# A change to a kernel

A Trainium2 kernel in raw Bass. Each change is traced through the code before it is run; then its result is given, and at the end why.

## The inputs

From the reference program:

~~~python
kernel_name = 'mk_dlrm_tower_d1_rec_r8_6da897'
~~~

The reference program's inputs, by name, type and shape:

~~~text
dense_ctx: float32 [2048, 16]
ids: int32 [2048, 39]
tbl_0: float32 [125000, 16]
tbl_1: float32 [125000, 16]
tbl_2: float32 [1250, 16]
tbl_3: float32 [125000, 16]
tbl_4: float32 [1000, 16]
tbl_5: float32 [1250, 16]
tbl_6: float32 [12500, 16]
tbl_7: float32 [1000, 16]
tbl_8: float32 [1000, 16]
tbl_9: float32 [125000, 16]
tbl_10: float32 [1250, 16]
tbl_11: float32 [1250, 16]
tbl_12: float32 [12500, 16]
tbl_13: float32 [1000, 16]
tbl_14: float32 [12500, 16]
tbl_15: float32 [1000, 16]
tbl_16: float32 [125000, 16]
tbl_17: float32 [125000, 16]
tbl_18: float32 [12500, 16]
tbl_19: float32 [12500, 16]
tbl_20: float32 [125000, 16]
tbl_21: float32 [1000, 16]
tbl_22: float32 [12500, 16]
tbl_23: float32 [12500, 16]
tbl_24: float32 [125000, 16]
tbl_25: float32 [12500, 16]
tbl_26: float32 [12500, 16]
tbl_27: float32 [12500, 16]
tbl_28: float32 [1250, 16]
tbl_29: float32 [12500, 16]
tbl_30: float32 [1000, 16]
tbl_31: float32 [1250, 16]
tbl_32: float32 [12500, 16]
tbl_33: float32 [1250, 16]
tbl_34: float32 [1000, 16]
tbl_35: float32 [12500, 16]
tbl_36: float32 [1000, 16]
tbl_37: float32 [1000, 16]
tbl_38: float32 [125000, 16]
W_top1: float32 [272, 512]
b_top1: float32 [512]
W_top2: float32 [512, 256]
b_top2: float32 [256]
W_top3: float32 [256, 1]
L0_rec_w0: float32 [39, 39, 128]
L0_rec_w1: float32 [39, 64, 128]
L0_rec_w2: float32 [39, 64, 128]
L0_rec_b0: float32 [128]
L0_rec_b1: float32 [128]
L0_rec_b2: float32 [128]
~~~

## The kernel

This version passes the check below.

~~~python
from contextlib import ExitStack
import concourse.bass as bass
from concourse import mybir
P = 128
B = 2048
F = 39
D = 16
S = 128
HALF = S // 2
BT = B // P
LANES = 4
Q = D // LANES
CHUNK = LANES * P
CHUNKS = BT * Q
ROT = 3
ROWS0 = ROT * F
ROTATIONS = list(range((F + 1) // 2))
T0 = -(-len(ROTATIONS) // ROT)
ROWS = F + ROT * T0
T1 = (F + 1) // 2
I0 = (T0 + 1) // 2
TILES0 = [tuple(range(2 * j, min(2 * j + 2, T0))) for j in range(I0)]
I1 = T1 // 2
PRODS = 8
HIS = 6
LOS = 4
SPREAD_PLACE = 5
TRANSPOSE_PLACE = 17
STACK_PLACE = 18
ROT_PLACE = 21
DIRECT1_PLACE = 0
RELU2_PLACE = 3
MAPS1_PLACE = 5
DIRECT0_PLACE = 6
GATHER_PLACE = 2
SUM_PLACE = 7
QUARTERS = [range(F * i // 4, F * (i + 1) // 4) for i in range(4)]
LAG = 4
H1 = 512
H2 = 256
DENSE = 16
M1 = H1 // P
M2 = H2 // P
NB = 512
BLOCKS = B // NB
ALU = mybir.AluOpType
ACT = mybir.ActivationFunctionType
F32 = mybir.dt.float32
I32 = mybir.dt.int32
F32R = mybir.dt.float32r
WHOLE, V, G = "whole", "V", "G"
KINDS1 = [V, G, WHOLE, G, V, G, WHOLE, G, V, WHOLE]
KINDS2 = [V, G, WHOLE, G, V, WHOLE, G, G, V, G]
MID = "TT0T000"
HEAD2 = I1 - MID.count("T")
LAYER1 = [(1, j, kind) for j, kind in enumerate(KINDS1)]
LAYER0 = [(0, j, WHOLE) for j in range(I0)]
LAYER2 = [(2, j, kind) for j, kind in enumerate(KINDS2)]
HEAD, TAIL = LAYER2[:HEAD2], LAYER2[HEAD2:]
MIDDLE = [(TAIL if x == "T" else LAYER0)[MID[:i].count(x)] for i, x in enumerate(MID)]
ITEMS = LAYER1 + MIDDLE + HEAD
FIRST_ITEMS = LAYER1 + LAYER0 + HEAD
LAST_ITEMS = LAYER1 + TAIL + HEAD + TAIL
TWICE = len(TAIL)
def count(items, kinds):
    return sum(kind in kinds for _, _, kind in items)
NI = len(ITEMS)
NS = count(ITEMS, (V, G))
STORED = (WHOLE, G)
NP = count(ITEMS, STORED)
WHOLE1, WHOLE2 = ([j for _, j, kind in layer if kind == WHOLE] for layer in (LAYER1, LAYER2))
SPLIT1, SPLIT2 = ([j for _, j, kind in layer if kind != WHOLE] for layer in (LAYER1, LAYER2))
ALL = (WHOLE, V, G)
assert Q % 2 == 0 and NP * Q % PRODS == 0 and NS * Q % HIS == 0 and NS * Q % LOS == 0 and len(TAIL) == 3
assert 2 * H1 <= len(SPLIT1) * 2 * S and M1 * H2 <= len(SPLIT2) * 2 * S
def wait_past(eng, sem, value):
    if not isinstance(value, int) or value > 0:
        eng.wait_ge(sem, value)
def before(c, kinds=ALL):
    start = count(LAYER0, kinds)
    if isinstance(c, int) and c == 0:
        return start
    return start + count(FIRST_ITEMS, kinds) + count(ITEMS, kinds) * (c - 1)
def items_of(c):
    if isinstance(c, int):
        return LAYER0 if c < 0 else FIRST_ITEMS if c == 0 else LAST_ITEMS if c == CHUNKS - 1 else ITEMS
    return ITEMS
def upto(c, k, kinds=ALL):
    own = count(items_of(c)[:k + 1], kinds)
    return own if isinstance(c, int) and c < 0 else before(c, kinds) + own
def at(c, layer, j, late=False):
    where = [k for k, item in enumerate(items_of(c)) if item[:2] == (layer, j)]
    return where[-1 if late else 0]
def place(items, k):
    return k - len(TAIL) if items is FIRST_ITEMS else k
def back(c, k, n, kinds=ALL):
    while True:
        for i in range(k - 1, -1, -1):
            n -= items_of(c)[i][2] in kinds
            if n == 0:
                return c, i
        if isinstance(c, int) and c < 0:
            return None
        c, k = c - 1, len(items_of(c - 1))
def dlrm_tower(nc, tables, ids, dense_t, ident, w0a, w0b, w1_whole, w2_whole, w_split, cin_bias, wt1, bt1,
               wt2, bt2, wt3, x0rows, logits, out):
    with ExitStack() as ctx:
        def sb(name, shape, dt=F32):
            return ctx.enter_context(nc.sbuf_tensor(name, shape, dt))
        def ps(name, shape, dt=F32):
            return ctx.enter_context(nc.psum_tensor(name, shape, dt))
        def sem(name):
            return ctx.enter_context(nc.semaphore(name))
        ident_sb = sb("ident_sb", [P, P])
        w0_sb = sb("w0_sb", [P, T0, S])
        w1_sb = sb("w1_sb", [P, 2 * len(WHOLE1), S])
        w2_sb = sb("w2_sb", [P, 2 * len(WHOLE2), S])
        w_hi = sb("w_hi", [P, NS, 2, S], F32R)
        w_lo = sb("w_lo", [P, NS, 2, S], F32R)
        cb_sb = sb("cb_sb", [P, 3])
        wt3_sb = sb("wt3_sb", [P, M2])
        bt1_sb = sb("bt1_sb", [P, M1])
        bt2_sb = sb("bt2_sb", [P, M2])
        ids_sb = sb("ids_sb", [P, F], I32)
        emb = sb("emb", [P, F, D])
        emb_rot = sb("emb_rot", [P, D, ROWS0])
        x0stack = sb("x0stack", [ROWS0, CHUNK])
        x0rot = sb("x0rot", [P, T0, CHUNK])
        x0rep = sb("x0rep", [P, TWICE + I1, 2, CHUNK])
        prod = sb("prod", [P, PRODS, 2, CHUNK])
        hi = sb("hi", [P, HIS, 2, CHUNK], F32R)
        lo = sb("lo", [P, LOS, 2, CHUNK], F32R)
        direct = sb("direct", [P, 2, 2, CHUNK])
        lanesum = sb("lanesum", [P, 2, CHUNK // 2])
        logit = sb("logit", [P, 2, P])
        ps_v = ps("ps_v", [P, 2, CHUNK])
        maps1 = ps("maps1", [P, CHUNK])
        maps2 = ps("maps2", [P, CHUNK])
        ps_z0 = ps("ps_z0", [P, CHUNK])
        ps_z1 = ps("ps_z1", [P, CHUNK])
        ps_z2 = ps("ps_z2", [P, CHUNK])
        ps_x = ps("ps_x", [P, CHUNK])
        stage0 = prod[:, 0:2, :, :].rearrange("p a b n -> p (a b n)")[:, 0:2 * T0 * S] \
            .rearrange("p (a g m) -> p a g m", a=2, m=S)
        stage = x0rep[:, 0:5, :, :].rearrange("p a b n -> p (a b n)")[:, 0:NS * 2 * S] \
            .rearrange("p (k g m) -> p k g m", g=2, m=S)
        once = x0rep[:, I1 - TWICE:I1, :, :].rearrange("p a b n -> p (a b n)")
        dense_sb = once[0:DENSE, 0:B]
        wt1_sb = once[:, B:B + 2 * H1].rearrange("p (k m) -> p k m", k=2)
        wt2_sb = x0rot[:, 0:2, :].rearrange("p a n -> p (a n)").rearrange("p (k m) -> p k m", k=M1)
        wt1d_sb = x0rot[0:DENSE, 2, 0:H1]
        all_logits = x0rep[:, 3:I1 - TWICE, :, :].rearrange("p a b n -> p (a b n)") \
            .rearrange("p (k n) -> p k n", k=2)
        hidden = x0rep[:, 0:3, :, :].rearrange("p a b n -> p (a b) n")
        y_sb = direct[0:1, :, :, :].rearrange("p a b n -> p (a b n)")
        w1_hi, w1_lo = (w[:, 0:2 * H1 // (2 * S), :, :].rearrange("p k g m -> p (k g m)")
                        .rearrange("p (k m) -> p k m", k=2) for w in (w_hi, w_lo))
        w2_hi, w2_lo = (w[:, NS - M1 * H2 // (2 * S):, :, :].rearrange("p k g m -> p (k g m)")
                        .rearrange("p (k m) -> p k m", k=M1) for w in (w_hi, w_lo))
        logit_hi, logit_lo = hi[:, 0, :, :], lo[:, 0, :, :]
        hidden_hi, hidden_lo = (x[:, 2:4, :, :].rearrange("p a b n -> p (a b) n") for x in (hi, lo))
        ps_h1 = (ps_v[:, 0, :], ps_v[:, 1, :], maps1[:, :], maps2[:, :])
        s_ids = [sem(f"s_ids{i}") for i in range(4)]
        s_cin_w = sem("s_cin_w")
        s_mlp_c = sem("s_mlp_c")
        s_mlp_w = sem("s_mlp_w")
        s_spill = sem("s_spill")
        s_reload = sem("s_reload")
        s_store = sem("s_store")
        s_rot_start = sem("s_rot_start")
        s_rot = sem("s_rot")
        s_rep = [sem(f"s_rep{j}") for j in range(I1)]
        s_gather = [sem(f"s_gather{i}") for i in range(4)]
        s_w0 = sem("s_w0")
        s_whi = sem("s_whi")
        s_wlo = sem("s_wlo")
        s_spread = sem("s_spread")
        s_xt = sem("s_xt")
        s_stack = sem("s_stack")
        s_prod = sem("s_prod")
        s_hi = sem("s_hi")
        s_lov = sem("s_lov")
        s_log = sem("s_log")
        s_used = sem("s_used")
        s_maps1 = sem("s_maps1")
        s_maps2 = sem("s_maps2")
        s_direct0 = sem("s_direct0")
        s_direct1 = sem("s_direct1")
        s_direct2 = sem("s_direct2")
        s_add = sem("s_add")
        s_sum = sem("s_sum")
        s_h1 = sem("s_h1")
        s_h1r = sem("s_h1r")
        s_h1_lo = sem("s_h1_lo")
        s_mlp_hi = sem("s_mlp_hi")
        s_mlp_lo = sem("s_mlp_lo")
        s_logit_hi = sem("s_logit_hi")
        s_logit_lo = sem("s_logit_lo")
        s_h2 = sem("s_h2")
        s_h2r = sem("s_h2r")
        s_y = sem("s_y")
        s_yc = sem("s_yc")
        s_out = sem("s_out")
        CIN_LOADS = 7
        ADDS = 2 * Q
        block = ctx.enter_context(nc.Block())
        def pair(parity, j):
            return x0rep[:, j + (TWICE if parity and j >= HEAD2 else 0), :, :]
        def wait_lo(eng, c, k):
            kind = items_of(c)[k][2]
            eng.wait_ge(s_lov if kind == V else s_log, upto(c, k, (kind,)))
        def wait_split_free(eng, c, k, buffers):
            past = back(c, k, buffers, (V, G))
            if past:
                eng.wait_ge(s_used, upto(*past))
        def slot_of(q, c, k, kinds, buffers):
            own = count(items_of(c)[:k], kinds)
            if isinstance(c, int) and c < 0:
                return own
            return (before(c if isinstance(c, int) and c == 0 else Q + q, kinds) + own) % buffers
        def split_slot(q, c, k, buffers):
            return slot_of(q, c, k, (V, G), buffers)
        def product_of(q, c, k):
            if items_of(c)[k][2] == V:
                return ps_v[:, :, :]
            return prod[:, slot_of(q, c, k, STORED, PRODS), :, :]
        def make_lo(eng, op, c, q, k, done):
            eng.wait_ge(s_hi, upto(c, k, (V, G)))
            wait_split_free(eng, c, k, LOS)
            op(lo[:, split_slot(q, c, k, LOS), :, :], product_of(q, c, k),
               hi[:, split_slot(q, c, k, HIS), :, :].bitcast(F32),
               ALU.subtract).then_inc(done, 1)
        def store_rows(eng, n, parity):
            eng.wait_ge(s_stack, n + 1)
            eng.nop(nofuse=True)
            if not isinstance(n, int) or n > 1:
                eng.wait_ge(s_prod, upto(n - 2, I1 - 1))
                eng.nop(nofuse=True)
            for at_row, rows in ((0, F), (F, ROWS - F)):
                eng.dma_start(x0rows[parity, at_row:at_row + rows, :], x0stack[0:rows, :]).then_inc(s_store, 16)
        def rotations(eng, n, parity):
            eng.wait_ge(s_store, 32 * (n + 1))
            eng.nop(nofuse=True)
            if not isinstance(n, int) or n > 0:
                c = n - 2
                eng.wait_ge(s_prod, upto(c, at(c, 0, I0 - 1)))
                eng.nop(nofuse=True)
            start = isinstance(n, int) and n == 0
            groups = ((0, 2, s_rot_start), (2, T0 - 2, s_rot)) if start else ((0, T0, s_rot),)
            for first, tiles, landed in groups:
                for i in range(ROT):
                    rows = x0rows[parity, T0 * i + first:T0 * i + first + 1, :]
                    rows = bass.AP(rows.tensor, rows.offset, [[CHUNK, F], [1, tiles * CHUNK]])
                    eng.dma_start(x0rot[F * i:F * (i + 1), first:first + tiles, :].rearrange("p a n -> p (a n)"),
                                  rows).then_inc(landed, 16)
        @block.sync
        def _(sp):
            def replicate(n, parity):
                c = n - 1
                for j in list(range(HEAD2, I1)) + list(range(HEAD2)):
                    if (not isinstance(n, int) or n > 0) and (2, j) in [x[:2] for x in items_of(c)]:
                        sp.wait_ge(s_prod, upto(c, at(c, 2, j)))
                        sp.nop(nofuse=True)
                    for i in range(2):
                        rows = x0rows[parity, 4 * j + 2 * i:4 * j + 2 * i + 1, :]
                        rows = bass.AP(rows.tensor, rows.offset, [[0, HALF], [1, 2 * CHUNK]])
                        sp.dma_start(pair(parity, j)[HALF * i:HALF * (i + 1), :, :].rearrange("p b n -> p (b n)"),
                                     rows).then_inc(s_rep[j], 16)
            def spill(t):
                sp.wait_ge(s_add, ADDS * (t + 1))
                sp.nop(nofuse=True)
                sp.dma_start(logits[:, :, bass.ds(P * t, P)], logit[:, :, :]).then_inc(s_spill, 16)
            def load_ids(t, i):
                first, fields = QUARTERS[i][0], len(QUARTERS[i])
                if not isinstance(t, int) or t > 0:
                    sp.wait_ge(s_gather[i], 16 * fields * t)
                    sp.nop(nofuse=True)
                sp.dma_start(ids_sb[:, first:first + fields],
                             ids[bass.ds(t, 1), :, first:first + fields].rearrange("o p f -> (o p) f")) \
                    .then_inc(s_ids[i], 16)
            def step(t, q):
                c = Q * t + q
                replicate(c + 1, (q + 1) % 2)
            for i in range(4):
                load_ids(0, i)
            for dst, src in ((stage, w_split.rearrange("p (k g) m -> p k g m", g=2)),
                             (stage0[:, 0, :, :], w0a), (stage0[:, 1, :, :], w0b),
                             (ident_sb[:, :], ident), (w1_sb[:, :, :], w1_whole),
                             (w2_sb[:, :, :], w2_whole), (cb_sb[:, :], cin_bias)):
                sp.dma_start(dst, src).then_inc(s_cin_w, 16)
            for dst, src in ((wt3_sb[:, :], wt3), (bt1_sb[:, :], bt1), (bt2_sb[:, :], bt2)):
                sp.dma_start(dst, src).then_inc(s_mlp_c, 16)
            for i in range(4):
                load_ids(1, i)
            sp.wait_ge(s_wlo, 1)
            store_rows(sp, 0, 0)
            rotations(sp, 0, 0)
            replicate(0, 0)
            store_rows(sp, 1, 1)
            rotations(sp, 1, 1)
            step(0, 0)
            load_ids(2, 0)
            load_ids(2, 1)
            step(0, 1)
            load_ids(2, 2)
            with sp.Fori(0, BT - 2) as t:
                step(t, 2)
                load_ids(t + 2, 3)
                step(t, 3)
                load_ids(t + 3, 0)
                step(t + 1, 0)
                load_ids(t + 3, 1)
                spill(t)
                step(t + 1, 1)
                load_ids(t + 3, 2)
            for q in range(2, Q):
                step(BT - 2, q)
            step(BT - 1, 0)
            spill(BT - 2)
            for q in range(1, Q - 1):
                step(BT - 1, q)
            end = CHUNKS - 1
            sp.wait_ge(s_prod, upto(end, at(end, 2, I1 - 1)))
            sp.dma_start(dense_sb, dense_t).then_inc(s_mlp_w, 16)
            sp.dma_start(wt1_sb, wt1[0:2 * P, :].rearrange("(k p) m -> p k m", p=P)).then_inc(s_mlp_w, 16)
            sp.dma_start(wt1d_sb, wt1[2 * P:, :]).then_inc(s_mlp_w, 16)
            sp.dma_start(wt2_sb, wt2.rearrange("(k p) m -> p k m", p=P)).then_inc(s_mlp_w, 16)
            sp.wait_ge(s_spill, 16 * (BT - 1))
            sp.wait_ge(s_prod, upto(end, at(end, 2, HEAD2 - 1)))
            sp.dma_start(all_logits[:, :, 0:P * (BT - 1)], logits[:, :, 0:P * (BT - 1)]).then_inc(s_reload, 16)
            sp.wait_ge(s_yc, BLOCKS)
            sp.dma_start(out.rearrange("b o -> o b"), y_sb).then_inc(s_out, 16)
            sp.wait_ge(s_out, 16)
        @block.gpsimd
        def _(pool):
            def gather(i, fields):
                for f in fields:
                    pool.indirect_dma_start(
                        emb[:, f, :], None, tables[f][:, :],
                        bass.IndirectOffsetOnAxis(ap=ids_sb[:, f:f + 1], axis=0)).then_inc(s_gather[i], 16)
            def lane_sums(t, q):
                c, half = Q * t + q, CHUNK // 2
                r = direct[:, q % 2, :, :]
                pool.wait_ge(s_direct0, c + 1)
                pool.wait_ge(s_direct1, c + 1)
                pool.wait_ge(s_direct2, c + 1)
                done = ADDS * t + (2 * q - 1 if q else 0)
                wait_past(pool, s_add, done)
                if q == 0:
                    pool.tensor_tensor(lanesum[:, :, :], r[:, :, 0:half], r[:, :, half:], ALU.add) \
                        .then_inc(s_add, 1)
                    pool.wait_ge(s_add, done + 1)
                else:
                    pool.tensor_tensor(lanesum[:, :, :], lanesum[:, :, :], r[:, :, 0:half], ALU.add) \
                        .then_inc(s_add, 1)
                    pool.wait_ge(s_add, done + 1)
                    pool.tensor_tensor(lanesum[:, :, :], lanesum[:, :, :], r[:, :, half:], ALU.add) \
                        .then_inc(s_add, 1)
                    pool.wait_ge(s_add, done + 2)
                pool.sem_inc(s_sum, 1)
                if q == Q - 1:
                    last = isinstance(t, int) and t == BT - 1
                    if last:
                        pool.wait_ge(s_prod, upto(c, at(c, 2, HEAD2 - 1)))
                    else:
                        wait_past(pool, s_spill, 16 * t)
                    pool.tensor_tensor(all_logits[:, :, P * t:] if last else logit[:, :, :],
                                       lanesum[:, :, 0:P], lanesum[:, :, P:half], ALU.add).then_inc(s_add, 1)
            def step(t, q, tile=None, i=None):
                c = Q * t + q
                items = items_of(c)
                mine = [k for k, (_, _, kind) in enumerate(items) if kind == G]
                start, summed = GATHER_PLACE if q == 2 else 0, SUM_PLACE
                fields = list(QUARTERS[i]) if tile is not None else []
                for n, k in enumerate(mine):
                    if n == summed and (not isinstance(c, int) or c > 0):
                        lane_sums(*((t, q - 1) if q else (t - 1, Q - 1)))
                    if n == start and fields:
                        pool.wait_ge(s_ids[i], 16 * (tile + 1))
                        pool.nop(nofuse=True)
                        pool.wait_ge(s_spread, ROT * tile)
                        pool.nop(nofuse=True)
                    make_lo(pool, pool.tensor_tensor, c, q, k, s_log)
                    if n >= start and fields:
                        take = -(-len(fields) // (len(mine) - n))
                        gather(i, fields[:take])
                        fields = fields[take:]
                assert not fields
            for i in range(4):
                pool.wait_ge(s_ids[i], 16)
                gather(i, QUARTERS[i])
            pool.wait_ge(s_spread, ROT)
            for i in range(2):
                pool.wait_ge(s_ids[i], 32)
                gather(i, QUARTERS[i])
            step(0, 0, 1, 2)
            step(0, 1, 1, 3)
            with pool.Fori(0, BT - 2) as t:
                step(t, 2, t + 2, 0)
                step(t, 3, t + 2, 1)
                step(t + 1, 0, t + 2, 2)
                step(t + 1, 1, t + 2, 3)
            step(BT - 2, 2)
            step(BT - 2, 3)
            for q in range(Q - 1):
                step(BT - 1, q)
            step(BT - 1, Q - 1)
            lane_sums(BT - 1, Q - 1)
        @block.vector
        def _(dve):
            def wait_prod_free(c, k):
                if items_of(c)[k][2] == V:
                    past = back(c, k, 1, (V,))
                    if past:
                        wait_lo(dve, *past)
                    return
                past = back(c, k, PRODS, STORED)
                if past is None:
                    return
                if items_of(past[0])[past[1]][2] == WHOLE:
                    dve.wait_ge(s_used, upto(*past))
                else:
                    wait_lo(dve, *past)
            def twice(x):
                return x[:, None, :].broadcast_to([P, 2, CHUNK])
            def rotate(n, j, out):
                if j == 0:
                    dve.wait_ge(s_xt, n + 1)
                start = isinstance(n, int) and n == 0
                if start and j == 0:
                    dve.wait_ge(s_rot_start, 16 * ROT)
                if j == (1 if start else 0):
                    dve.wait_ge(s_rot, 16 * ROT * (n + 1))
                tiles = len(TILES0[j])
                nc.vector.tensor_tensor(out[0:ROWS0, 0:tiles, :],
                                        ps_x[0:ROWS0, None, :].broadcast_to([ROWS0, tiles, CHUNK]),
                                        x0rot[0:ROWS0, 2 * j:2 * j + tiles, :], ALU.mult).then_inc(s_prod, 1)
            def product(c, q, k):
                layer, j, _ = items_of(c)[k]
                out = product_of(q, c, k)
                wait_prod_free(c, k)
                if layer == 0:
                    rotate(c + 1, j, out)
                    return
                chunk, parity, maps, made = c, q % 2, maps1, s_maps1
                if layer == 2:
                    maps, made = maps2, s_maps2
                    if j >= HEAD2 and k < at(c, 2, 0):
                        chunk, parity = c - 1, (q + 1) % 2
                if j == 0:
                    dve.wait_ge(made, 2 * (c + 1))
                dve.wait_ge(s_rep[j], 32 * (chunk + 1))
                nc.vector.tensor_tensor(out, pair(parity, j), twice(maps), ALU.mult) \
                    .then_inc(s_prod, 1)
            def step(t, q, late):
                c = Q * t + q
                items = items_of(c)
                for k, (layer, j, kind) in enumerate(items):
                    waits = items is LAST_ITEMS and (layer, j) == (2, 0)
                    while late and (late[0][3] <= k or waits or kind == V):
                        ago, q1, k1, _ = late.pop(0)
                        make_lo(dve, nc.vector.tensor_tensor, c - ago, q1, k1, s_lov)
                    product(c, q, k)
                    if kind == V:
                        late.append((0, q, k, k + LAG))
                return [(ago + 1, q1, k1, due - len(items)) for ago, q1, k1, due in late]
            dve.wait_ge(s_cin_w, 16 * CIN_LOADS)
            nc.vector.tensor_tensor(w0_sb[:, :, :], stage0[:, 0, :, :], stage0[:, 1, :, :], ALU.add) \
                .then_inc(s_w0, 1)
            dve.wait_ge(s_whi, 1)
            nc.vector.tensor_tensor(w_lo[:, :, :, :], stage, w_hi[:, :, :, :].bitcast(F32),
                                    ALU.subtract).then_inc(s_wlo, 1)
            dve.wait_ge(s_w0, 1)
            for j in range(I0):
                rotate(0, j, product_of(0, -1, j))
            late = []
            for q in range(Q):
                late = step(0, q, late)
            with dve.Fori(1, BT - 1) as t:
                for q in range(Q):
                    late = step(t, q, late)
            for q in range(Q):
                late = step(BT - 1, q, late)
            end = CHUNKS - 1
            for _, q, k, _ in late:
                make_lo(dve, nc.vector.tensor_tensor, end, q, k, s_lov)
            def subtract(dst, x, x_hi, done):
                nc.vector.tensor_tensor(dst, x, x_hi.bitcast(F32), ALU.subtract).then_inc(done, 1)
            dve.wait_ge(s_mlp_hi, 1)
            subtract(w1_lo, wt1_sb, w1_hi, s_mlp_lo)
            dve.wait_ge(s_mlp_hi, 2)
            subtract(w2_lo, wt2_sb, w2_hi, s_mlp_lo)
            def mlp(n):
                wait_past(dve, s_h2, M2 * n)
                for m in range(M1):
                    dve.wait_ge(s_h1r, 2 * (M1 * n + m + 1))
                    subtract(hidden_lo[:, m, :], hidden[:, m, :], hidden_hi[:, m, :], s_h1_lo)
                if not isinstance(n, int) or n < BLOCKS - 1:
                    dve.wait_ge(s_logit_hi, n + 1)
                    subtract(logit_lo, all_logits[:, :, bass.ds(NB * n + NB, NB)], logit_hi, s_logit_lo)
            mlp(0)
            with dve.Fori(1, BLOCKS - 1) as n:
                mlp(n)
            mlp(BLOCKS - 1)
        @block.scalar
        def _(act):
            def spread(t):
                for i in range(4):
                    act.wait_ge(s_gather[i], 16 * len(QUARTERS[i]) * (t + 1))
                wait_past(act, s_xt, Q * t)
                for i in range(ROT):
                    nc.scalar.activation(emb_rot[:, :, F * i:F * (i + 1)].rearrange("p d f -> p f d"),
                                         emb[:, :, :], ACT.Copy).then_inc(s_spread, 1)
            def stack_copy(n):
                act.wait_ge(s_xt, n + 1)
                wait_past(act, s_store, 32 * n)
                nc.scalar.activation(x0stack[:, :], ps_x[0:ROWS0, :], ACT.Copy).then_inc(s_stack, 1)
            def relu_maps(z, layer, rows, maps, contracted, done):
                act.wait_ge(s_used, contracted)
                for half in (0, HALF):
                    nc.scalar.activation(maps[half:half + HALF, :], z[rows:rows + HALF, :], ACT.Relu,
                                         bias=cb_sb[rows:rows + HALF, layer:layer + 1]).then_inc(done, 1)
            def relu_direct(z, layer, rows, parity, done):
                nc.scalar.activation(direct[rows:rows + HALF, parity, 0, :], z[rows:rows + HALF, :], ACT.Relu,
                                     bias=cb_sb[rows:rows + HALF, layer:layer + 1]).then_inc(done, 1)
            def relu2(c, parity, contracted):
                act.wait_ge(s_used, contracted)
                nc.scalar.activation(direct[:, parity, 1, :], ps_z2[:, :], ACT.Relu,
                                     bias=cb_sb[:, 2:3]).then_inc(s_direct2, 1)
            def round_hi(c, q, k):
                act.wait_ge(s_prod, upto(c, k))
                wait_split_free(act, c, k, HIS)
                nc.scalar.activation(hi[:, split_slot(q, c, k, HIS), :, :], product_of(q, c, k),
                                     ACT.Copy).then_inc(s_hi, 1)
            def step(t, q):
                c = Q * t + q
                items = items_of(c)
                more, first = items is not LAST_ITEMS, items is FIRST_ITEMS
                ahead = more and items_of(c + 1) is not LAST_ITEMS
                head = at(c, 2, 0)
                for k, (layer, j, kind) in enumerate(items):
                    if k == head:
                        if not first:
                            act.wait_ge(s_prod, upto(c, at(c, 2, I1 - 1)))
                        relu_maps(ps_z1, 1, HALF, maps2, upto(c, I1 - 1), s_maps2)
                    if kind != WHOLE:
                        round_hi(c, q, k)
                    if k == SPREAD_PLACE and q == 2 and ahead:
                        spread(t + 1)
                    if k == place(items, STACK_PLACE) and ahead:
                        stack_copy(c + 2)
                        store_rows(act, c + 2, q % 2)
                    if k == place(items, ROT_PLACE) and ahead:
                        rotations(act, c + 2, q % 2)
                    if k == head + DIRECT1_PLACE:
                        relu_direct(ps_z1, 1, 0, q % 2, s_direct1)
                    if k == head + RELU2_PLACE and not first:
                        relu2(c - 1, (q + 1) % 2, upto(c, at(c, 2, I1 - 1)))
                    if k == head + MAPS1_PLACE and more:
                        relu_maps(ps_z0, 0, 0, maps1, upto(c, at(c, 0, I0 - 1)), s_maps1)
                    if k == head + DIRECT0_PLACE and more:
                        wait_past(act, s_sum, c)
                        relu_direct(ps_z0, 0, HALF, (q + 1) % 2, s_direct0)
            act.wait_ge(s_cin_w, 16 * CIN_LOADS)
            nc.scalar.activation(w_hi[:, :, :, :], stage, ACT.Copy).then_inc(s_whi, 1)
            spread(0)
            stack_copy(0)
            relu_maps(ps_z0, 0, 0, maps1, I0, s_maps1)
            relu_direct(ps_z0, 0, HALF, 0, s_direct0)
            stack_copy(1)
            for q in range(Q):
                step(0, q)
            with act.Fori(1, BT - 1) as t:
                for q in range(Q):
                    step(t, q)
            for q in range(Q):
                step(BT - 1, q)
            end = CHUNKS - 1
            act.wait_ge(s_mlp_w, 16 * 4)
            act.wait_ge(s_used, upto(end, I1 - 1))
            nc.scalar.activation(w1_hi, wt1_sb, ACT.Copy).then_inc(s_mlp_hi, 1)
            relu2(end, end % 2, upto(end, len(LAST_ITEMS) - 1))
            nc.scalar.activation(w2_hi, wt2_sb, ACT.Copy).then_inc(s_mlp_hi, 1)
            act.wait_ge(s_mlp_c, 16 * 3)
            def mlp(n):
                for m in range(M1):
                    act.wait_ge(s_h1, M1 * n + m + 1)
                    if m == 0:
                        wait_past(act, s_h2, M2 * n)
                    for h in (hidden, hidden_hi):
                        nc.scalar.activation(h[:, m, :], ps_h1[m], ACT.Relu,
                                             bias=bt1_sb[:, m:m + 1]).then_inc(s_h1r, 1)
                if not isinstance(n, int) or n < BLOCKS - 1:
                    if isinstance(n, int) and n == BLOCKS - 2:
                        act.wait_ge(s_add, ADDS * BT)
                    nc.scalar.activation(logit_hi, all_logits[:, :, bass.ds(NB * n + NB, NB)],
                                         ACT.Copy).then_inc(s_logit_hi, 1)
                for m, z in enumerate((ps_z0, ps_z1)):
                    act.wait_ge(s_h2, M2 * n + m + 1)
                    if m == 0:
                        wait_past(act, s_y, n)
                    nc.scalar.activation(hidden[:, M1 + m, :], z[:, :], ACT.Relu,
                                         bias=bt2_sb[:, m:m + 1]).then_inc(s_h2r, 1)
                act.wait_ge(s_y, n + 1)
                if isinstance(n, int) and n == 0:
                    act.wait_ge(s_sum, CHUNKS)
                nc.scalar.activation(y_sb[0:1, bass.ds(NB * n, NB)], ps_z2[0:1, :], ACT.Copy).then_inc(s_yc, 1)
            mlp(0)
            with act.Fori(1, BLOCKS - 2) as n:
                mlp(n)
            mlp(BLOCKS - 2)
            mlp(BLOCKS - 1)
        @block.tensor
        def _(pe):
            def transposes(n, q, rotated):
                wait_past(pe, s_stack, n)
                wait_past(pe, s_prod, rotated)
                for d in range(LANES):
                    last = nc.tensor.transpose(ps_x[0:ROWS0, P * d:P * (d + 1)],
                                               emb_rot[:, LANES * q + d, :], ident_sb[:, :])
                last.then_inc(s_xt, 1)
            def whole(item, x, w, tiles, z, first, final, counted, rows=P):
                pe.wait_ge(s_prod, item)
                for i, tile in enumerate(tiles):
                    last = nc.tensor.matmul(z[:, :], w[0:rows, tile, :], x[0:rows, i, :],
                                            start=first and i == 0, stop=final and i == len(tiles) - 1)
                if counted:
                    last.then_inc(s_used, 1)
            def low_passes(c, q, k, done):
                layer, j, _ = items_of(c)[k]
                z, row = (ps_z0, ps_z1, ps_z2)[layer], split_row(layer, j)
                lo_slot = split_slot(q, c, k, LOS)
                wait_lo(pe, c, k)
                for i in range(2):
                    last = nc.tensor.matmul(z[:, :], w_hi[:, row, i, :], lo[:, lo_slot, i, :],
                                            start=False, stop=j == I1 - 1 and i == 1)
                last.then_inc(s_used, done)
            def split_row(layer, j):
                return SPLIT1.index(j) if layer == 1 else len(SPLIT1) + SPLIT2.index(j)
            def contract(c, q, k, counted=True):
                layer, j, kind = items_of(c)[k]
                x = None if kind == V else product_of(q, c, k)
                z = (ps_z0, ps_z1, ps_z2)[layer]
                if j == 0:
                    wait_past(pe, (s_direct0, s_direct1, s_direct2)[layer], c + 1 if layer == 0 else c)
                if layer == 0:
                    whole(upto(c, k), x, w0_sb, TILES0[j], z, j == 0, j == I0 - 1, counted, ROWS0)
                    return
                if kind == WHOLE:
                    w, wholes = (w1_sb, WHOLE1) if layer == 1 else (w2_sb, WHOLE2)
                    tile = 2 * wholes.index(j)
                    whole(upto(c, k), x, w, (tile, tile + 1), z, j == 0, j == I1 - 1, counted)
                    return
                hi_slot, row = split_slot(q, c, k, HIS), split_row(layer, j)
                pe.wait_ge(s_hi, upto(c, k, (V, G)))
                for i in range(2):
                    for w in (w_lo, w_hi):
                        nc.tensor.matmul(z[:, :], w[:, row, i, :], hi[:, hi_slot, i, :],
                                         start=j == 0 and i == 0 and w is w_lo, stop=False)
            def step(t, q):
                c = Q * t + q
                items = items_of(c)
                ahead = items is not LAST_ITEMS and items_of(c + 1) is not LAST_ITEMS
                held = None
                for k, (layer, j, kind) in enumerate(items):
                    if k == place(items, TRANSPOSE_PLACE) and ahead:
                        if q == Q - 2:
                            pe.wait_ge(s_spread, ROT * (t + 2))
                        transposes(c + 2, (q + 2) % Q, upto(c, at(c, 0, I0 - 1)))
                    ends = j == (I0 if layer == 0 else I1) - 1 or k == len(items) - 1
                    if held is not None and ends and kind == WHOLE:
                        low_passes(c, q, held, 1)
                        held = None
                    contract(c, q, k, held is None)
                    if held is not None:
                        low_passes(c, q, held, 1 if kind != WHOLE else 2)
                        held = None
                    if kind != WHOLE:
                        held = k
                        if ends:
                            low_passes(c, q, k, 1)
                            held = None
            pe.wait_ge(s_cin_w, 16 * CIN_LOADS)
            pe.wait_ge(s_spread, ROT)
            transposes(0, 0, 0)
            pe.wait_ge(s_w0, 1)
            for k in range(I0):
                contract(-1, 0, k)
            transposes(1, 1, I0)
            pe.wait_ge(s_wlo, 1)
            for q in range(Q):
                step(0, q)
            with pe.Fori(1, BT - 1) as t:
                for q in range(Q):
                    step(t, q)
            for q in range(Q):
                step(BT - 1, q)
            pe.wait_ge(s_mlp_c, 16 * 3)
            pe.wait_ge(s_mlp_w, 16 * 4)
            pe.wait_ge(s_reload, 16)
            pe.wait_ge(s_direct0, CHUNKS)
            pe.wait_ge(s_direct1, CHUNKS)
            def three_passes(z, w_high, w_low, x_high, x_low, first, final):
                nc.tensor.matmul(z, w_low, x_high, start=first, stop=False)
                nc.tensor.matmul(z, w_high, x_high, start=False, stop=False)
                return nc.tensor.matmul(z, w_high, x_low, start=False, stop=final)
            def mlp(n):
                cols = bass.ds(NB * n, NB)
                wait_past(pe, s_h1r, 2 * M1 * n)
                start = isinstance(n, int) and n == 0
                if not start:
                    pe.wait_ge(s_logit_lo, n)
                for m in range(M1):
                    ms = slice(P * m, P * (m + 1))
                    for k in range(2):
                        if start:
                            nc.tensor.matmul(ps_h1[m], wt1_sb[:, k, ms], all_logits[:, k, cols], start=k == 0,
                                             stop=False)
                        else:
                            three_passes(ps_h1[m], w1_hi[:, k, ms], w1_lo[:, k, ms], logit_hi[:, k, :],
                                         logit_lo[:, k, :], k == 0, False)
                    nc.tensor.matmul(ps_h1[m], wt1d_sb[:, ms], dense_sb[:, cols], start=False, stop=True) \
                        .then_inc(s_h1, 1)
                wait_past(pe, s_h2r, M2 * n)
                if start:
                    pe.wait_ge(s_mlp_lo, 2)
                for k in range(M1):
                    pe.wait_ge(s_h1_lo, M1 * n + k + 1)
                    for m, z in enumerate((ps_z0, ps_z1)):
                        ms = slice(P * m, P * (m + 1))
                        last = three_passes(z[:, :], w2_hi[:, k, ms], w2_lo[:, k, ms], hidden_hi[:, k, :],
                                            hidden_lo[:, k, :], k == 0, k == M1 - 1)
                        if k == M1 - 1:
                            last.then_inc(s_h2, 1)
                wait_past(pe, s_yc, n)
                if isinstance(n, int) and n == 0:
                    pe.wait_ge(s_direct2, CHUNKS)
                for k in range(M2):
                    pe.wait_ge(s_h2r, M2 * n + k + 1)
                    last = nc.tensor.matmul(ps_z2[0:1, :], wt3_sb[:, k:k + 1], hidden[:, M1 + k, :],
                                            start=k == 0, stop=k == M2 - 1)
                last.then_inc(s_y, 1)
            mlp(0)
            with pe.Fori(1, BLOCKS) as n:
                mlp(n)
def kernel(**inputs):
    import numpy as np
    import concourse.bacc as bacc
    from concourse.bass_utils import run_bass_kernel_spmd as run
    f32 = np.float32
    x = {k: np.asarray(v) for k, v in inputs.items()}
    w0 = x["L0_rec_w0"]
    w0a, w0b = np.zeros((P, T0, S), f32), np.zeros((P, T0, S), f32)
    h = np.arange(F)
    for n, r in enumerate(ROTATIONS):
        i, t = divmod(n, T0)
        k = (h + r) % F
        w0a[i * F + h, t] = w0[h, k]
        if r:
            w0b[i * F + h, t] = w0[k, h]
    def pairs(w):
        full = np.zeros((2 * T1, HALF, S), f32)
        full[:F] = w
        by_half = full.reshape(I1, 2, 2, HALF, S).transpose(0, 2, 1, 3, 4)
        return np.ascontiguousarray(by_half.reshape(T1, P, S).transpose(1, 0, 2))
    swap = np.r_[HALF:S, 0:HALF]
    w1, w2 = pairs(x["L0_rec_w1"][:, :, swap]), pairs(x["L0_rec_w2"])
    def tiles(w, items):
        return np.ascontiguousarray(w[:, [2 * j + i for j in items for i in range(2)]])
    cin_bias = np.stack([x["L0_rec_b0"], x["L0_rec_b1"][swap], x["L0_rec_b2"]], axis=1)
    wt1 = x["W_top1"][np.r_[swap, S:S + S + DENSE]]
    arrays = {
        "ids": np.concatenate([x["ids"].reshape(BT, P, F), np.zeros((1, P, F), x["ids"].dtype)]),
        "dense_t": np.ascontiguousarray(x["dense_ctx"].T),
        "ident": np.eye(P, dtype=f32),
        "w0a": w0a,
        "w0b": w0b,
        "w1_whole": tiles(w1, WHOLE1),
        "w2_whole": tiles(w2, WHOLE2),
        "w_split": np.concatenate([tiles(w1, SPLIT1), tiles(w2, SPLIT2)], axis=1),
        "cin_bias": np.ascontiguousarray(cin_bias),
        "wt1": np.ascontiguousarray(wt1),
        "bt1": np.ascontiguousarray(x["b_top1"].reshape(M1, P).T),
        "wt2": x["W_top2"],
        "bt2": np.ascontiguousarray(x["b_top2"].reshape(M2, P).T),
        "wt3": np.ascontiguousarray(x["W_top3"].reshape(M2, P).T),
    }
    tables = {f"tbl_{f}": x[f"tbl_{f}"] for f in range(F)}
    nc = bacc.Bacc("TRN2", target_bir_lowering=False, num_devices=1)
    def dram(name, a):
        return nc.dram_tensor(name, a.shape, mybir.dt.from_np(a.dtype), kind="ExternalInput").ap()
    tbl_aps = [dram(f"tbl_{f}", tables[f"tbl_{f}"]) for f in range(F)]
    aps = {name: dram(name, a) for name, a in arrays.items()}
    out = nc.dram_tensor("out", (B, 1), F32, kind="ExternalOutput").ap()
    x0rows = nc.dram_tensor("x0rows", (2, ROWS, CHUNK), F32, kind="Internal").ap()
    logits = nc.dram_tensor("logits", (P, 2, P * (BT - 1)), F32, kind="Internal").ap()
    dlrm_tower(nc, tbl_aps, x0rows=x0rows, logits=logits, out=out, **aps)
    arrays.update(tables)
    r = run(nc, [arrays], core_ids=[0])
    return r.results[0]["out"]
~~~

## The check

Each version is built for the chip and then run in the instruction-level simulator with its race detector on. The run must end, and the outputs must be finite and agree with the reference within bounds. A version can fail by a data race, a semaphore race, a deadlock, NaN or inf, wrong values, a read of memory that it has not written, or a refusal by the build. The simulator fills memory that was never written with NaN and refuses most reads of bytes that still belong to an earlier tile.

## Change 1, to the kernel above

~~~diff
--- before.py
+++ after.py
@@ -248,11 +248,10 @@
             start = isinstance(n, int) and n == 0
             groups = ((0, 2, s_rot_start), (2, T0 - 2, s_rot)) if start else ((0, T0, s_rot),)
             for first, tiles, landed in groups:
-                for i in range(ROT):
-                    rows = x0rows[parity, T0 * i + first:T0 * i + first + 1, :]
-                    rows = bass.AP(rows.tensor, rows.offset, [[CHUNK, F], [1, tiles * CHUNK]])
-                    eng.dma_start(x0rot[F * i:F * (i + 1), first:first + tiles, :].rearrange("p a n -> p (a n)"),
-                                  rows).then_inc(landed, 16)
+                rows = x0rows[parity, first:first + 1, :]
+                rows = bass.AP(rows.tensor, rows.offset, [[T0 * CHUNK, ROT], [CHUNK, F], [1, tiles * CHUNK]])
+                eng.dma_start(x0rot[0:ROWS0, first:first + tiles, :].rearrange("p a n -> p (a n)"),
+                              rows).then_inc(landed, 16)
         @block.sync
         def _(sp):
             def replicate(n, parity):
@@ -261,11 +260,9 @@
                     if (not isinstance(n, int) or n > 0) and (2, j) in [x[:2] for x in items_of(c)]:
                         sp.wait_ge(s_prod, upto(c, at(c, 2, j)))
                         sp.nop(nofuse=True)
-                    for i in range(2):
-                        rows = x0rows[parity, 4 * j + 2 * i:4 * j + 2 * i + 1, :]
-                        rows = bass.AP(rows.tensor, rows.offset, [[0, HALF], [1, 2 * CHUNK]])
-                        sp.dma_start(pair(parity, j)[HALF * i:HALF * (i + 1), :, :].rearrange("p b n -> p (b n)"),
-                                     rows).then_inc(s_rep[j], 16)
+                    rows = x0rows[parity, 4 * j:4 * j + 1, :]
+                    rows = bass.AP(rows.tensor, rows.offset, [[2 * CHUNK, 2], [0, HALF], [1, 2 * CHUNK]])
+                    sp.dma_start(pair(parity, j).rearrange("p b n -> p (b n)"), rows).then_inc(s_rep[j], 16)
             def spill(t):
                 sp.wait_ge(s_add, ADDS * (t + 1))
                 sp.nop(nofuse=True)
@@ -428,9 +425,9 @@
                     dve.wait_ge(s_xt, n + 1)
                 start = isinstance(n, int) and n == 0
                 if start and j == 0:
-                    dve.wait_ge(s_rot_start, 16 * ROT)
+                    dve.wait_ge(s_rot_start, 16)
                 if j == (1 if start else 0):
-                    dve.wait_ge(s_rot, 16 * ROT * (n + 1))
+                    dve.wait_ge(s_rot, 16 * (n + 1))
                 tiles = len(TILES0[j])
                 nc.vector.tensor_tensor(out[0:ROWS0, 0:tiles, :],
                                         ps_x[0:ROWS0, None, :].broadcast_to([ROWS0, tiles, CHUNK]),
@@ -449,7 +446,7 @@
                         chunk, parity = c - 1, (q + 1) % 2
                 if j == 0:
                     dve.wait_ge(made, 2 * (c + 1))
-                dve.wait_ge(s_rep[j], 32 * (chunk + 1))
+                dve.wait_ge(s_rep[j], 16 * (chunk + 1))
                 nc.vector.tensor_tensor(out, pair(parity, j), twice(maps), ALU.mult) \
                     .then_inc(s_prod, 1)
             def step(t, q, late):
~~~

### Trace

1. The hunks, in order.
   - Hunk 1, `rotations`: three loads into `x0rot` become one per group. The source has three dims, `[[T0 * CHUNK, ROT], [CHUNK, F], [1, tiles * CHUNK]]`, and the destination is `x0rot[0:ROWS0, ...]`. `landed` rises 16 per group, not 48.
   - Hunk 2, `replicate`: two loads into `pair(parity, j)` become one, with source `[[2 * CHUNK, 2], [0, HALF], [1, 2 * CHUNK]]`. `s_rep[j]` rises 16, not 32.
   - Hunk 3, `rotate`: the waits on `s_rot_start` and `s_rot` drop to 16 and `16 * (n + 1)`.
   - Hunk 4, `product`: the wait on `s_rep[j]` drops to `16 * (chunk + 1)`.

2. Constants. F = 39, so ROTATIONS has 20 entries, T0 = 7, ROWS = 39 + 21 = 60, ROWS0 = 117, I0 = 4, T1 = 20, I1 = 10, TWICE = 3, HEAD2 = 7. CHUNK = 512 floats.

3. Do the rotation addresses agree with the old ones? The old source for i began at row `T0 * i + first` and stepped one row per h.
   - The new one starts at row `first`, with i stepping 7 * 512 elements (7 rows) and h stepping one row. Destination partition 39 * i + h is the flat index of (i, h), so row 7i + first + h lands there as before.
   - First group: first = 0, tiles = 2, 117 * 1024 elements on each side. Second: first = 2, tiles = 5, 117 * 2560 each side. Later ones: tiles = 7, 117 * 3584 each side.
   - The highest row touched is 14 + 38 + 6 = 58, below 60. The 2-tile and 5-tile groups stay inside it also (14 + 2 + 38 + 4 = 58). No out-of-bounds read and no unwritten row: `store_rows` writes rows 0..38 and then 39..59.

4. Do the replica addresses agree? For i = 0 and 1 the old source rows were 4j and 4j + 2, each read as two rows and repeated to 64 partitions.
   - The new outer step, 2 * CHUNK, is two rows, the middle step is 0 over 64, and the inner run is 1024 elements. Partition 64 * i + p receives rows 4j + 2i and 4j + 2i + 1.
   - At j = 9 the rows are 36..39, all written. The destination is 128 * 1024 elements and the source 2 * 64 * 1024, which are equal.
   - The repeat is on the source; no destination element is named twice.

5. Is each SBUF side legal? The Trainium skill's DMA page warns that an SBUF access pattern whose later dims step partitions is mis-addressed. Here both SBUF sides are `[partitions, contiguous run]`: `x0rot[0:ROWS0, first:first + tiles, :]` merges adjacent dims to at most 3584 elements, and `pair(...)` merges [2, 512] to 1024. The partition step stays in dim 0. The three-dim patterns are on DRAM only, where flat steps are correct.

6. Could the build refuse the unequal dims, (3, 39, n) against (117, n) and (2, 64, 1024) against (128, 1024)? Element totals match, the innermost runs match, and both sides walk in the same order. The Trainium skill's account of engine choice takes the slowest dim of each side separately and a k dividing both, so a transfer need not have the same outer dim on both sides. Whether the builder also compares shapes is not in the printed lines. This remains the main uncertainty.

7. How are the transfers divided? Rotations: the sizes are 3 and 117, so k = 3 (it was 13). Replicas: 2 and 128, so k = 2 (it was 16). That is slower. Descriptor counts are 117 and 128 rows in all, even if cut into smaller pieces far below 65,535 per engine. The full increment is still 16 whatever k is, because the sequencer supplies 16 - k.

8. `s_rot` by hand.
   - n = 0: `s_rot_start` reaches 16 and `rotate(0, 0)` waits for 16; it reads tiles 0 and 1, which that group wrote. `s_rot` reaches 16 with tiles 2..6 and `rotate(0, 1)` waits for 16.
   - n = 1: `rotations` first waits for `s_prod` at item (0, 3) of chunk -1, value 4, so every reader of the old `x0rot` has finished, and `rotate(0, 1)` had waited for `s_rot` 16. It then reaches 32 and `rotate(1, 0)` waits for 32.
   - n = 30: the value is 16 * 31 = 496, and the wait is the same. The last, n = 63, gives 1024 on both sides.
   - Since each new issue follows the last consumer of the previous load, two rotation loads never share the count in flight.

9. `s_rep[j]` by hand, j = 0..6. `replicate(0)` gives 16 and chunk 0 waits for 16. `replicate(1)` waits for `s_prod` at item (2, j) of chunk 0, whose product had waited for 16, so 16 to 32 comes strictly after. Middle chunk 30: 496 against 16 * 31. Last chunk 63: 1024 against 1024.

10. j = 7..9 use two buffers. In steady state `replicate(n)` waits for item (2, j) of chunk n - 1, which follows item (1, j) of the same chunk on the in-order vector queue; that item waited for 16 * n. So load n - 1 has landed before load n is issued, and the buffer's previous content, of chunk n - 2, has been read.
    - The first pair differs: `(2, 7)` is not in FIRST_ITEMS, so `replicate(1)` has no such wait. Could load 1 meet chunk 0's wait for 16? The loads go to distinct buffers from one queue, and the skill says completion is not FIFO there and that the sequencer would post 14 of the 16 early, so on a chip 14 + 14 could exceed 16 early.
    - Between them, SP waits in `store_rows(sp, 1, 1)` for `s_stack` 2 and in `rotations(sp, 1, 1)` for `s_store` 64 and `s_prod` 4. None of these is fed by load 0 of j = 7, so no printed line closes this fully.
    - Before the edit the wait was for 32 with 64 possibly in flight from the same queue: the same relation, each figure halved. The edit adds no new issuer or new unordered pair. A small risk of C or B remains.

11. DRAM reuse. `store_rows(eng, n, parity)` waits for `s_prod` at item (1, 9) of chunk n - 2. That product follows all `s_rep` waits for chunk n - 2, at 16 * (n - 1), and all rotation waits for n - 2. Each now covers the one full load, so reads of `x0rows[parity]` are over before it is rewritten.

12. Are there other consumers of the changed semaphores? `s_rep`, `s_rot` and `s_rot_start` are waited on only in `rotate` and `product`, and all three waits are changed. No wait exceeds what is posted, so no hang follows. The end phase rewrites `x0rep` and `x0rot` after `s_prod` of the last items, which transitively covers the loads.

13. Weighing. Addresses, element order, counts and reuse all agree. The riskiest new access is the merged load into `pair(parity, j)`, closed by `dve.wait_ge(s_rep[j], 16 * (chunk + 1))`. Still open are a shape comparison by the builder and the initial two-load overlap of step 10. The forecast is a pass, with slower loads.

Verdict before the run: it passes the check (chance of passing: 73 in 100).

### Result

The version failed with a semaphore race.

~~~text
SemaphoreRace: SP (I-106) increments semaphore 119:s_rep7 from 16 to 32 and is not ordered after DVE (I-1678)'s wait for it >= 16, which can be met by SP (I-87) (incremented it to 16) and also by this update: on hardware the wait may pass after either.
~~~

## Trying a fix

Step 10 found it: I-87 is chunk 0's `s_rep7` load, I-106 chunk 1's, and DVE's wait for 16 (I-1678) counts only I-87. A repair must order chunk 1's load after that wait. `s_rep8` and `s_rep9` have the same gap, since FIRST_ITEMS lacks those layer-2 items too.

~~~diff
--- before.py
+++ after.py
@@ -260,4 +260,7 @@
                     if (not isinstance(n, int) or n > 0) and (2, j) in [x[:2] for x in items_of(c)]:
                         sp.wait_ge(s_prod, upto(c, at(c, 2, j)))
+                        sp.nop(nofuse=True)
+                    elif isinstance(n, int) and n > 0:
+                        sp.wait_ge(s_prod, upto(c, at(c, 1, j)))
                         sp.nop(nofuse=True)
                     rows = x0rows[parity, 4 * j:4 * j + 1, :]
~~~

For n = 1 and j = 7, 8, 9, SP now waits for `s_prod` 12, 13, 14. The DVE product at each count has passed its wait for `s_rep[j]` at 16, so the next increment follows it. Those products need only loads that SP issued earlier, so no cycle arises. Later chunks already wait on layer-2 products. The remaining risk is a second fault in the merged transfers that the first message hid. Chance of passing: 88 in 100.

The patched version passed the check.

The run confirms the added order; the patched version was not run on a chip. The patch cures the fault but orders more than needed: waiting for the first load's full `s_rep[j]` count would do. So "A repair must order chunk 1's load after that wait" is too strict. Loads 7 to 9 of chunk 1 now follow chunk 0's matching products, though they use other buffers. No run tested a j alone.

## Why change 1 failed

An increment that a wait did not count, and that can meet the wait in place of one it counted, must be ordered after that wait, or after the increments it counted. The message reports the pair of updates that can meet the wait; the Trainium skill's DMA page gives the reason: loads in flight on one semaphore fill each other's count. Chip harm is unclear: `s_store` 64 covers it if the stores share load 0's engines. With k = 2 load 0 would be on engines 0 and 1, and a 39-row store with k = 13 would use both. The original lacked this wait.

The trace in hindsight. Step 10 reached the exact place and found "no printed line closes this fully". It then discounted the finding with "the same relation, each figure halved", assuming that an unordered pair resembling the passing one is safe. Its claim that the edit adds no "new unordered pair" is not borne out either: the check accepted the old pair and refused the new one. That comparison was also false by step 7's own numbers. The old loads had k = 16 and nothing posted early. The new ones have k = 2, so 14 of each 16 come at once. If SP issued the second load before the first had landed, 14 + 14 = 28 would exceed the wait of 16; on a chip the `s_store` wait may rule that out.

Step 13 named `dve.wait_ge(s_rep[j], 16 * (chunk + 1))` as the line that closes the risk. It is the very wait that two updates can meet. Step 11's "Each now covers the one full load" fails for the same reason: for chunk 0 and j = 7 to 9 the wait at 16 does not by itself show that load 0's read of `x0rows` is over. Step 10 also left unused the ordered-write rule for the `s_store` increments, which bears on the chip question. The patched version supplies the `s_prod` wait that step 10 found missing for `replicate(1)`, taken from layer 1 in place of layer 2.

To carry over. To carry over, as a rule: when a change merges DMAs and rescales the waits on their shared semaphore, check for every trip, the first ones included, that the next load's increment, where it can meet the wait on the previous load in place of that load's own, is ordered after that wait or after that load's full count. Recompute k and the early 16 − k posts too, and leave an unclosed pair open even if the passing code has it.
